# Signalling and evacuating the last feed-forward layer one token tile at a time, with the matching waits of the streamed w3 weights and a re-ordered tail for the final chunk

A Trainium2 kernel in raw Bass, reviewed for correctness before it was run.

## The reference

~~~python
import numpy as np
import jax
import jax.numpy as jnp
def _softmax(x, axis=-1):
    return jax.nn.softmax(x, axis=axis)
def _gelu(x):
    return jax.nn.gelu(x, approximate=True)
def _silu(x):
    return jax.nn.silu(x)
def _sigmoid(x):
    return jax.nn.sigmoid(x)
def _layernorm(x, axis=-1, eps=1e-05):
    m = jnp.mean(x, axis=axis, keepdims=True)
    v = jnp.var(x, axis=axis, keepdims=True)
    return (x - m) / jnp.sqrt(v + eps)
def _scatter_add(tgt, idx, src, axis=0):
    return tgt.at[idx].add(src)
def _segment_sum(src, seg, n):
    return jax.ops.segment_sum(src, seg, n)
kernel_name = 'mk_sandwich_d1_jaxref_r4_e309be'
def setup_inputs(seed: int=0):
    np.random.seed(seed)
    _w = jnp.asarray
    def _L0_attn_setup():
        import jax, jax.numpy as jnp
        import numpy as np
        D_MODEL = 256
        SCALE = float(np.sqrt(D_MODEL))
        key = jax.random.key(seed)
        k1, k2, k3 = jax.random.split(key, 3)
        input_data = jax.random.normal(k1, (4, 512, D_MODEL), dtype=jnp.float32)
        qk = jax.random.normal(k2, (D_MODEL, D_MODEL), dtype=jnp.float32) / SCALE
        ov = jax.random.normal(k3, (D_MODEL, D_MODEL), dtype=jnp.float32) / SCALE
        return {'input_data': input_data, 'qk': qk, 'ov': ov}
    _L0_attn_in = _L0_attn_setup()
    def _L0_ffn_setup():
        import jax, jax.numpy as jnp
        import numpy as np
        D_IN, D_HID = (256, 1024)
        def _ternary(key, shape):
            return jax.random.randint(key, shape, -1, 2).astype(jnp.float32)
        def _tlin(x, w, s):
            return jnp.einsum('bsi,oi->bso', x, w) * s
        key = jax.random.key(seed)
        ks = jax.random.split(key, 12)
        inv = lambda fan: 1.0 / np.sqrt(fan).astype(np.float32)
        return {'x': jax.random.normal(ks[0], (4, 512, D_IN), dtype=jnp.float32), 'w1_w': _ternary(ks[1], (D_HID, D_IN)), 'w1_s': jax.random.uniform(ks[2], (D_HID,), dtype=jnp.float32) * inv(D_IN), 'w2_w': _ternary(ks[3], (D_HID, D_IN)), 'w2_s': jax.random.uniform(ks[4], (D_HID,), dtype=jnp.float32) * inv(D_IN), 'h1_w': _ternary(ks[5], (D_HID, D_HID)), 'h1_s': jax.random.uniform(ks[6], (D_HID,), dtype=jnp.float32) * inv(D_HID), 'h2_w': _ternary(ks[7], (D_HID, D_HID)), 'h2_s': jax.random.uniform(ks[8], (D_HID,), dtype=jnp.float32) * inv(D_HID), 'w3_w': _ternary(ks[9], (D_IN, D_HID)), 'w3_s': jax.random.uniform(ks[10], (D_IN,), dtype=jnp.float32) * inv(D_HID)}
    _L0_ffn_in = _L0_ffn_setup()
    _d = {'L0_attn_input_data': _L0_attn_in['input_data'], 'L0_attn_qk': _L0_attn_in['qk'], 'L0_attn_ov': _L0_attn_in['ov'], 'L0_ffn_w1_w': _L0_ffn_in['w1_w'], 'L0_ffn_w1_s': _L0_ffn_in['w1_s'], 'L0_ffn_w2_w': _L0_ffn_in['w2_w'], 'L0_ffn_w2_s': _L0_ffn_in['w2_s'], 'L0_ffn_h1_w': _L0_ffn_in['h1_w'], 'L0_ffn_h1_s': _L0_ffn_in['h1_s'], 'L0_ffn_h2_w': _L0_ffn_in['h2_w'], 'L0_ffn_h2_s': _L0_ffn_in['h2_s'], 'L0_ffn_w3_w': _L0_ffn_in['w3_w'], 'L0_ffn_w3_s': _L0_ffn_in['w3_s']}
    _x0 = _d['L0_attn_input_data']
    _d['L0_attn_input_data'] = jax.random.normal(jax.random.fold_in(jax.random.key(seed), 1), (8, 512, 256), dtype=_x0.dtype)
    del _x0
    return _d
def reference(L0_attn_input_data, L0_attn_qk, L0_attn_ov, L0_ffn_w1_w, L0_ffn_w1_s, L0_ffn_w2_w, L0_ffn_w2_s, L0_ffn_h1_w, L0_ffn_h1_s, L0_ffn_h2_w, L0_ffn_h2_s, L0_ffn_w3_w, L0_ffn_w3_s):
    def _L0_attn_ref(input_data, qk, ov):
        import jax, jax.numpy as jnp
        import numpy as np
        D_MODEL = 256
        SCALE = float(np.sqrt(D_MODEL))
        S = input_data.shape[1]
        scores = jnp.einsum('bsd,de,bte->bst', input_data, qk, input_data) / SCALE
        causal = jnp.tril(jnp.ones((S, S), dtype=bool))
        scores = jnp.where(causal, scores, -jnp.inf)
        attn = jax.nn.softmax(scores, axis=-1)
        return jnp.einsum('bst,btd,de->bse', attn, input_data, ov)
    def _L0_ffn_ref(x, w1_w, w1_s, w2_w, w2_s, h1_w, h1_s, h2_w, h2_s, w3_w, w3_s):
        import jax, jax.numpy as jnp
        import numpy as np
        D_IN, D_HID = (256, 1024)
        def _ternary(key, shape):
            return jax.random.randint(key, shape, -1, 2).astype(jnp.float32)
        def _tlin(x, w, s):
            return jnp.einsum('bsi,oi->bso', x, w) * s
        h = jax.nn.silu(_tlin(x, w1_w, w1_s)) * _tlin(x, w2_w, w2_s)
        h = jax.nn.gelu(_tlin(h, h1_w, h1_s), approximate=False)
        h = jax.nn.gelu(_tlin(h, h2_w, h2_s), approximate=False)
        return _tlin(h, w3_w, w3_s)
    x = L0_attn_input_data
    x = x + _layernorm(_L0_attn_ref(_layernorm(x, axis=-1), L0_attn_qk, L0_attn_ov), axis=-1)
    x = x + _layernorm(_L0_ffn_ref(_layernorm(x, axis=-1), L0_ffn_w1_w, L0_ffn_w1_s, L0_ffn_w2_w, L0_ffn_w2_s, L0_ffn_h1_w, L0_ffn_h1_s, L0_ffn_h2_w, L0_ffn_h2_s, L0_ffn_w3_w, L0_ffn_w3_s), axis=-1)
    return x
_drawn_inputs = setup_inputs
def setup_inputs(seed=0):
    import zlib
    import numpy as np
    out = dict(_drawn_inputs(seed))
    spreads = {}
    factors = {}
    for name, (base, spread) in spreads.items():
        noise = np.random.default_rng([zlib.crc32(name.encode()), seed]).standard_normal(out[name].shape)
        drawn = base * np.exp(spread * noise) if base else spread * noise
        out[name] = jnp.asarray(drawn.astype(out[name].dtype))
    for name, factor in factors.items():
        out[name] = (out[name] * factor).astype(out[name].dtype)
    return out
~~~

## The kernel before

This version passed the check below.

Parts that the change does not touch are left out, as marked.

~~~python
import concourse.bass as bass
from concourse import mybir
from contextlib import ExitStack
P = 128
def sandwich_kernel(nc, x_in, qk_in, ov_in, w1_in, w2_in, h1_in, h2_in, w3_in,
                    scales_in, w3_scale_in, out):
    fp32, fp32r = mybir.dt.float32, mybir.dt.float32r
    bf16, u16, i32 = mybir.dt.bfloat16, mybir.dt.uint16, mybir.dt.int32
    ALU, ACT, AX = mybir.AluOpType, mybir.ActivationFunctionType, mybir.AxisListType
    CHUNKS, S, D = x_in.shape
    HID = w1_in.shape[1] // (D // P)
    TT = S // P
    DT = D // P
    HT = HID // P
    EPS = 1e-5
    SCORE_SCALE = float(D) ** -0.5
    MASKED = -3.0e38
    BANK = 512
    TRI = [7 * P, 2 * P, 4 * P, 0]
    at = [(nc.sbuf_base + 63) // 64 * 64]
    def place(name, cols, dtype=fp32, over=None):
        offset = at[0] if over is None else over
# ... lines 23 to 27 left out
    W_PARTS = [("w1", w1_in), ("w2", w2_in), ("h1", h1_in), ("h2", h2_in), ("w3", w3_in)]
    W_COLS = sum(src.shape[1] for _, src in W_PARTS)
# ... lines 30 to 33 left out
    PIECE = 2048
    SLOTS = 4 * HT * S // PIECE
    pieces = [(n, src, c) for n, src in W_PARTS for c in range(0, src.shape[1], PIECE)]
    EARLY = SLOTS // 2
    assert len(pieces) <= SLOTS + EARLY
    POOL_PIECES = [1, 3, 8, 9]
    DVE_PIECES = [n for n in range(len(pieces)) if n not in POOL_PIECES]
    DVE_SUMS = [8]
    ACT_SUMS = [n for n in range(len(pieces)) if n not in DVE_SUMS]
    LAYERS = [("w1", "w2"), ("h1",), ("h2",), ("w3",)]
# ... lines 44 to 52 left out
    resid = place("resid", TT * D)[0]
    y_tok, y_at = place("y_tok", TT * D)
    n_tok, n_at = place("n_tok", TT * D)
    probs = place("probs", TT * D, over=n_at)[0]
# ... lines 57 to 60 left out
    GATES = 2 * DT
# ... lines 62 to 82 left out
    NORMS = ["x", "att", "mid", "out"]
# ... lines 84 to 98 left out
    def count_before(some, n):
        return sum(m < n for m in some)
    def col(t, i, n=BANK):
        return t[:, i * n:(i + 1) * n]
    ctx = ExitStack()
    with ctx:
        main = [ctx.enter_context(nc.psum_tensor(f"main{i}", [P, BANK], fp32)) for i in range(4)]
        side = [ctx.enter_context(nc.psum_tensor(f"side{i}", [P, BANK], fp32)) for i in range(4)]
        def sem(name):
            return ctx.enter_context(nc.semaphore(name))
        x_loaded, out_stored = sem("x_loaded"), sem("out_stored")
        dense_loaded, scales_loaded = sem("dense_loaded"), sem("scales_loaded")
        piece_loaded = [sem(f"piece_loaded{i}") for i in range(SLOTS)]
# ... lines 112 to 136 left out
        lo_set = [sem(f"hid{n}_lo_set") for n in range(3)]
        ff_psum, ff_read = sem("ff_psum"), sem("ff_read")
        w3_half_used = sem("w3_half_used")
        out_set = sem("out_set")
        block = ctx.enter_context(nc.Block())
# ... lines 142 to 146 left out
        FLAG_STAGES = [range(0, 1), range(1, len(LAYERS))]
        flag_psum = [main[0], side[2]]
        LAST_SUMS = HT - 3
        def read_flags(eng, flags, stage):
# ... lines 151 to 153 left out
        def wait_piece(eng, n):
            eng.wait_ge(piece_loaded[slot_of(n)], 16 * (n // SLOTS + 1))
        def wait_rounded(eng, n):
            if count_before(POOL_PIECES, n) > 0:
                eng.wait_ge(pool_rounded, count_before(POOL_PIECES, n))
            eng.wait_ge(dve_rounded, count_before(DVE_PIECES, n))
        def wait_summed(eng, n):
            eng.wait_ge(act_summed, count_before(ACT_SUMS, n))
            if count_before(DVE_SUMS, n) > 0:
                eng.wait_ge(dve_summed, count_before(DVE_SUMS, n))
        def round_piece(eng, n, done):
            wait_piece(eng, n)
            name, _, c = pieces[n]
            eng.tensor_copy(w[:, w_first[name] + c:w_first[name] + c + PIECE],
                            piece_slot(n)).then_inc(done, 1)
        @block.sync
        def _(sp):
            def load_x(a):
                if not isinstance(a, int):
                    sp.wait_ge(resid_kept, a)
                sp.dma_start(x_tok[:, :].rearrange("p (j d) -> p j d", j=TT),
                             x_in[a, :, :].rearrange("(j p) d -> p j d", p=P)).then_inc(x_loaded, 16)
            def store(f, parts=1):
                n = TT // parts
                for h in range(parts):
                    sp.wait_ge(out_set, TT * f + (h + 1) * n)
                    sp.dma_start(out[f, h * n * P:(h + 1) * n * P, :].rearrange("(j p) d -> p j d", p=P),
                                 y_tok[:, h * n * D:(h + 1) * n * D].rearrange("p (j d) -> p j d", j=n)
                                 ).then_inc(out_stored, 16)
            load_x(0)
            sp.dma_start(dense_raw[:, 0:DT * D], qk_in).then_inc(dense_loaded, 16)
            sp.dma_start(dense_raw[:, DT * D:2 * DT * D], ov_in).then_inc(dense_loaded, 16)
            sp.dma_start(scales[:, :], scales_in).then_inc(scales_loaded, 16)
            sp.dma_start(w3_scale[:, :], w3_scale_in.partition_broadcast(P)).then_inc(scales_loaded, 16)
            for n, (_, src, c) in enumerate(pieces):
                if n >= SLOTS:
                    wait_rounded(sp, slot_of(n) + 1)
                    wait_summed(sp, slot_of(n) + 1)
                sp.dma_start(piece_slot(n), src[:, c:c + PIECE]).then_inc(piece_loaded[slot_of(n)], 16)
            flags = [sp.alloc_register(f"sp_low_{g}") for g in range(len(LAYERS))]
            def weight_tiles(g, f, wait_for_place, layout):
                with sp.If_ne(flags[g], 0):
                    wait_for_place()
                    for n in range(HT):
                        if n > 0:
                            if g < 3:
                                sp.wait_ge((lin_psum, hid_psum[1], hid_psum[2])[g], HT * f + n)
                            elif n % 4 == 0:
                                sp.wait_ge(ff_psum, 2 * f + n // 4)
                            else:
                                sp.wait_ge(w3_half_used, (2 * TT - 2) * f + n - n // 4)
                        for dst, src in layout(n):
                            sp.dma_start(dst, src).then_inc(w_tile_loaded[g], 16)
            def columns(src, n):
                k = src.shape[1] // HID
                return src.rearrange("p (k o) -> p k o", k=k)[:, :, n * P:(n + 1) * P]
            def weight_tiles_0(a, f):
                def layout(n):
                    return [(n_tok[:, i * DT * P:(i + 1) * DT * P].rearrange("p (k o) -> p k o", k=DT),
                             columns(src, n)) for i, src in enumerate((w1_in, w2_in))]
                def free():
                    if f is None:
                        sp.wait_ge(fT_psum, DT * a + DT)
                    else:
                        sp.wait_ge(ff_psum, 2 * f + 2)
                        sp.wait_ge(fT_psum, DT * a + DT)
                weight_tiles(0, a, free, layout)
            def weight_tiles_123(f, a):
                for g, src in ((1, h1_in), (2, h2_in)):
                    def layout(n):
                        return [(y_tok[:, :].rearrange("p (k o) -> p k o", k=HT), columns(src, n))]
                    def free():
                        sp.wait_ge(out_stored, 16 * f + 16)
                        if g == 2:
                            sp.wait_ge(hid_psum[1], HT * f + HT)
                    weight_tiles(g, f, free, layout)
                def layout(n):
                    half = HT // 2 * D
                    return [(n_tok[:, 0:half], w3_in[:, n % 2 * half:(n % 2 + 1) * half])]
                def free():
                    if a is not None:
                        sp.wait_ge(fT_psum, DT * a + DT)
                weight_tiles(3, f, free, layout)
            read_flags(sp, flags, 0)
            weight_tiles_0(0, None)
            read_flags(sp, flags, 1)
            with sp.Fori(0, CHUNKS - 1) as i:
                load_x(i + 1)
                weight_tiles_123(i, i + 1)
                weight_tiles_0(i + 1, i)
                store(i)
            weight_tiles_123(CHUNKS - 1, None)
            store(CHUNKS - 1, parts=2)
            sp.wait_ge(out_stored, 16 * CHUNKS + 32)
        @block.gpsimd
        def _(pool):
            pool.memset(ident[:, :], 0.0).then_inc(const_set, 1)
            pool.memset(causal[:, :], 0.0).then_inc(const_set, 1)
            pool.memset(ones[:, :], 1.0).then_inc(const_set, 1)
            pool.memset(neg_half[:, :], -0.5).then_inc(const_set, 1)
            pool.memset(wait_here[:, :], 0.0).then_inc(const_set, 1)
            pool.memset(first_counts[:, 0:1], 0.0).then_inc(out_stored, 16)
            pool.memset(first_counts[:, 1:2], 0.0).then_inc(ff_read, TT)
            pool.wait_ge(const_set, 5)
            pool.affine_select(out=ident[:, :], in_=ident[:, :], compare_op=ALU.not_equal, fill=1.0,
                               base=0, pattern=[[-1, P]], channel_multiplier=1).then_inc(const_set, 1)
            pool.affine_select(out=causal[:, :], in_=causal[:, :], compare_op=ALU.is_ge, fill=MASKED,
                               base=0, pattern=[[-1, P]], channel_multiplier=1).then_inc(const_set, 1)
            def roots(n, c):
                for h in range(2):
                    pool.wait_ge(var_eps_set[n], 2 * c + h + 1)
                    half = slice(2 * h, 2 * h + 2)
                    pool.tensor_tensor(rstd[n][:, half], var_eps[n][:, half], neg_half[:, half],
                                       ALU.pow).then_inc(rstd_set[n], 1)
            def body(f, a):
# ... lines 269 to 278 left out
                if f is not None:
                    roots("out", f)
                if f is not None and a is not None:
                    for j in range(TT):
                        pool.wait_ge(normed["out"], TT * f + j + 1)
                        pool.tensor_tensor(col(y_tok, j, D), col(y_tok, j, D), col(resid, j, D),
                                           ALU.add).then_inc(out_set, 1)
            run(pool, body)
        @block.scalar
        def _(act):
# ... lines 289 to 291 left out
            def first_layer(f, o):
                act.wait_ge(gate_psum, HT * f + o + 1)
                if o >= GATES:
                    act.wait_ge(lo_set[0], HT * f + o - GATES + 1)
                act.activation(col(gated, o % GATES), main[2 * (o % 2)][:, :], ACT.Silu,
                               scale=scales[:, o:o + 1]).then_inc(gate_read, 1)
                if o >= 1:
                    first_high(f, o - 1)
            def first_high(f, o):
                act.wait_ge(lin_read, HT * f + o + 1)
                act.activation(col(hid_hi[0], o), col(gated, o % GATES), ACT.Copy).then_inc(hi_set[0], 1)
            def hidden(f, n, o):
                act.wait_ge(hid_psum[n], HT * f + o + 1)
                if o >= 2:
                    act.wait_ge(lo_set[n], HT * f + o - 1)
                elif n == 2:
                    act.wait_ge(lo_set[1], HT * f + HT - 1 + o)
                act.activation(col(hid_new, o % 2), main[o % 4][:, :], ACT.Gelu,
                               scale=scales[:, (n + 1) * HT + o:(n + 1) * HT + o + 1]
                               ).then_inc(gelu_set[n], 1)
# ... lines 312 to 336 left out
            def body(f, a):
                n = 0
                def between(count):
                    nonlocal n
                    if f is None:
                        for _ in range(count):
                            sum_piece(ACT_SUMS[n])
                            n += 1
                def h(layer, *tiles):
                    if f is not None:
                        for o in tiles:
                            hidden(f, layer, o)
                h(1, 0, 1, 2, 3)
# ... lines 350 to 353 left out
                for k in range(DT):
                    high(col(xT_hi, k), side[k][:, :], xT_psum, DT * a + k + 1, xT_hi_set)
                between(2)
                h(1, 4)
                for e in range(DT):
                    high(col(qT_hi, e), side[2 + e][:, :], q_psum, DT * a + e + 1, q_hi_set,
                         scale=SCORE_SCALE)
                h(1, 5)
                for i in range(2):
                    high(col(v_hi, i), side[i][:, :], v_psum, 2 * a + i + 1, v_hi_set)
                between(1)
                h(1, 6)
# ... lines 366 to 381 left out
                for k in range(DT):
                    high(col(fT_hi, k), side[k][:, :], fT_psum, DT * a + k + 1, fT_hi_set)
                between(1)
                for o in range(HT):
                    first_layer(a, o)
                    if o in (1, 3):
                        between(1)
                    if f is None and o == LAST_SUMS + 1:
                        set_flags(1)
                first_high(a, HT - 1)
# ... lines 392 to 396 left out
        def _(dve):
# ... lines 398 to 425 left out
            def x_tile(j):
                return col(x_tok, j, D)
            def n_tile(j):
                return col(n_tok, j, D)
            def y_tile(j):
                return col(y_tok, j, D)
            def norm_x_stats(a):
                dve.wait_ge(x_loaded, 16 * a + 16)
# ... lines 434 to 439 left out
            def first_gated(f, o):
                dve.wait_ge(lin_psum, HT * f + o + 1)
                dve.wait_ge(gate_read, HT * f + o + 1)
                slot = col(gated, o % GATES)
                dve.scalar_tensor_tensor(slot, main[2 * (o % 2) + 1][:, :],
                                         scales[:, HT + o:HT + o + 1], slot,
                                         ALU.mult, ALU.mult).then_inc(lin_read, 1)
            def first_low(f, o):
                low(col(hid_lo[0], o), col(gated, o % GATES), col(hid_hi[0], o), hi_set[0],
                    HT * f + o + 1, lo_set[0])
            def hidden(f, n, o):
                dve.wait_ge(gelu_set[n], HT * f + o + 1)
                dve.tensor_copy(col(hid_hi[n % 2], o), col(hid_new, o % 2)).then_inc(hi_set[n], 1)
                low(col(hid_lo[n % 2], o), col(hid_new, o % 2), col(hid_hi[n % 2], o), hi_set[n],
                    HT * f + o + 1, lo_set[n])
            def row_maxima(a, j):
                bank = side[(j + 2) % 4]
                dve.wait_ge(scores_psum, TT * a + j + 1)
                diag = bank[:, j * P:(j + 1) * P]
                dve.tensor_tensor(diag, diag, causal[:, :], ALU.add).then_inc(masked, 1)
                dve.wait_ge(masked, TT * a + j + 1)
                dve.tensor_reduce(row_max[:, j:j + 1], bank[:, 0:(j + 1) * P], AX.X, ALU.max,
                                  negate=True).then_inc(max_set, 1)
            def probs_low(a, j):
                w = (j + 1) * P
                low(pT_lo[:, TRI[j]:TRI[j] + w], side[(j + 2) % 4][:, 0:w],
                    pT_hi[:, TRI[j]:TRI[j] + w], pT_hi_set, TT * a + j + 1, pT_lo_set)
            def att_tile(j):
                return side[2 + j // 2][:, (j % 2) * D:(j % 2 + 1) * D]
            def norm_att_stats(a, h):
                half = slice(2 * h, 2 * h + 2)
                dve.wait_ge(att_psum, 2 * a + h + 1)
                dve.scalar_tensor_tensor(sum_eps[:, half], row_sum[:, half], EPS, row_sum[:, half],
                                         ALU.mult, ALU.mult).then_inc(sum_eps_set, 1)
                norm_stats("att", a, h, att_tile)
                dve.wait_ge(sum_eps_set, 2 * a + h + 1)
                dve.wait_ge(moments_set["att"], TT * a + 2 * h + 2)
                dve.tensor_tensor(var_eps["att"][:, half], variances("att", h), sum_eps[:, half],
                                  ALU.add).then_inc(var_eps_set["att"], 1)
            def update_x(a, h):
                norm_apply("att", a, h, n_tile, att_tile)
                for j in (2 * h, 2 * h + 1):
                    dve.wait_ge(normed["att"], TT * a + j + 1)
                    dve.tensor_tensor(x_tile(j), x_tile(j), n_tile(j), ALU.add).then_inc(x_updated, 1)
                dve.wait_ge(x_updated, TT * a + 2 * h + 2)
                norm_stats("mid", a, h, x_tile)
                add_eps("mid", a, h)
            def norm_mid_apply(a, h):
                norm_apply("mid", a, h, n_tile, x_tile)
            def read_out(f, h):
                if h == 0:
                    dve.wait_ge(out_stored, 16 * f + 16)
                dve.wait_ge(ff_psum, 2 * f + h + 1)
                for j in (2 * h, 2 * h + 1):
                    dve.tensor_tensor(col(y_tok, j, D), main[2 + h][:, (j % 2) * D:(j % 2 + 1) * D],
                                      w3_scale[:, :], ALU.mult).then_inc(ff_read, 1)
            def norm_out_stats(f, h):
                dve.wait_ge(ff_read, TT * (f + 1) + 2 * h + 2)
                norm_stats("out", f, h, y_tile)
                add_eps("out", f, h)
            def norm_out_apply(f, h):
                norm_apply("out", f, h, y_tile, y_tile)
            def add_resid(f, h):
                for j in (2 * h, 2 * h + 1):
                    dve.wait_ge(normed["out"], TT * f + j + 1)
                    dve.tensor_tensor(y_tile(j), y_tile(j), col(resid, j, D),
                                      ALU.add).then_inc(out_set, 1)
            def keep_resid(f, a):
                if f is not None:
                    dve.wait_ge(out_set, TT * f + TT)
                dve.tensor_copy(resid[:, :], x_tok[:, :]).then_inc(resid_kept, 1)
            def split_dense():
                dve.wait_ge(dense_hi_set, 1)
                dve.tensor_tensor(dense_lo[:, :], dense_raw[:, :], dense_hi[:, :].bitcast(fp32),
                                  ALU.subtract).then_inc(dense_lo_set, 1)
            def body(f, a):
                n = 0
                def between(count):
                    nonlocal n
                    if f is None:
                        for _ in range(count):
                            round_piece(dve, DVE_PIECES[n], dve_rounded)
                            n += 1
                def h(layer, *tiles):
                    if f is not None:
                        for o in tiles:
                            hidden(f, layer, o)
                h(1, 0, 1)
                if a is None:
                    h(1, *range(2, HT))
                    h(2, *range(HT))
                    for i in range(2):
                        read_out(f, i)
                        norm_out_stats(f, i)
                        norm_out_apply(f, i)
                        add_resid(f, i)
                    return
                norm_x_stats(a)
                h(1, 2)
                norm_x_apply(a)
                if f is None:
                    split_dense()
                h(1, 3)
                for k in range(DT):
                    low(col(xT_lo, k), side[k][:, :], col(xT_hi, k), xT_hi_set,
                        DT * a + k + 1, xT_lo_set)
                between(1)
                h(1, 4)
                for e in range(DT):
                    low(col(qT_lo, e), side[2 + e][:, :], col(qT_hi, e), q_hi_set,
                        DT * a + e + 1, q_lo_set, scale=SCORE_SCALE)
                h(1, 5)
                for i in range(2):
                    low(col(v_lo, i), side[i][:, :], col(v_hi, i), v_hi_set, 2 * a + i + 1, v_lo_set)
                    between(1 - i)
                h(1, 6)
                row_maxima(a, 0)
                row_maxima(a, 1)
                h(1, 7)
                row_maxima(a, 2)
                row_maxima(a, 3)
                h(2, 0)
                probs_low(a, 0)
                probs_low(a, 1)
                h(2, 1)
                probs_low(a, 2)
                h(2, 2)
                between(1)
                probs_low(a, 3)
                norm_att_stats(a, 0)
                h(2, 3)
                norm_att_stats(a, 1)
                update_x(a, 0)
                h(2, 4)
                update_x(a, 1)
                norm_mid_apply(a, 0)
                h(2, 5)
                norm_mid_apply(a, 1)
                between(1)
                h(2, 6, 7)
                for k in range(DT):
                    low(col(fT_lo, k), side[k][:, :], col(fT_hi, k), fT_hi_set,
                        DT * a + k + 1, fT_lo_set)
                if f is not None:
                    read_out(f, 0)
                    read_out(f, 1)
                between(1)
                if f is None:
                    for n_sum in DVE_SUMS:
                        wait_piece(dve, n_sum)
                        dve.tensor_reduce(low_sum[:, n_sum:n_sum + 1], low_halves(n_sum), AX.X,
                                          ALU.add).then_inc(dve_summed, 1)
                for o in range(HT):
                    first_gated(a, o)
                    if o > 0:
                        first_low(a, o - 1)
                    if o in (0, 3):
                        between(1)
                    if f is not None:
                        if o == 1:
                            norm_out_stats(f, 0)
                        if o == 2:
                            norm_out_stats(f, 1)
                        if o == 4:
                            norm_out_apply(f, 0)
                        if o == 5:
                            norm_out_apply(f, 1)
                first_low(a, HT - 1)
                keep_resid(f, a)
            dve.wait_ge(const_set, 7)
            run(dve, body)
        @block.tensor
        def _(pe):
            def three_pass(dst, lhs, rhs, start, stop):
                pe.matmul(dst, lhs[0], rhs[0], start=start, stop=False)
                pe.matmul(dst, lhs[0], rhs[1], start=False, stop=False)
                return pe.matmul(dst, lhs[1], rhs[0], start=False, stop=stop)
            def by_float32(dst, activations, weights, lhs_is_weight, start, stop):
                activations = activations.bitcast(fp32)
                lhs, rhs = (weights, activations) if lhs_is_weight else (activations, weights)
                return pe.matmul(dst, lhs, rhs, start=start, stop=stop)
            def keep_clock_up(products):
                for _ in range(products):
                    pe.matmul(main[3][:, 0:P], ident[:, :], ident[:, :])
            def transposes(a, n, done):
                for h in range(2):
                    pe.wait_ge(normed[n], TT * a + 2 * h + 2)
                    for k in range(DT):
                        for j in (2 * h, 2 * h + 1):
                            last = pe.transpose(side[k][:, j * P:(j + 1) * P],
                                                n_tok[:, j * D + k * P:j * D + (k + 1) * P],
                                                ident[:, :])
                        if h == 1:
                            last.then_inc(done, 1)
            def pair(hi, lo, first, cols):
                return hi[:, first:first + cols], lo[:, first:first + cols]
            def queries(a):
# ... lines 637 to 639 left out
                for e in range(DT):
                    for k in range(DT):
                        last = three_pass(side[2 + e][:, :], pair(dense_hi, dense_lo, k * D + e * P, P),
                                          pair(xT_hi, xT_lo, k * S, S), k == 0, k == DT - 1)
                    last.then_inc(q_psum, 1)
            def values(a):
                for t in range(TT):
                    for k in range(DT):
                        last = three_pass(side[t // 2][:, (t % 2) * D:(t % 2 + 1) * D],
                                          pair(xT_hi, xT_lo, k * S + t * P, P),
                                          pair(dense_hi, dense_lo, (DT + k) * D, D),
                                          k == 0, k == DT - 1)
                    if t % 2:
                        last.then_inc(v_psum, 1)
            def scores(a, j):
                if j == 0:
# ... lines 656 to 658 left out
                for k in range(DT):
                    last = three_pass(side[(j + 2) % 4][:, 0:(j + 1) * P],
                                      pair(qT_hi, qT_lo, k * S + j * P, P),
                                      pair(xT_hi, xT_lo, k * S, (j + 1) * P), k == 0, k == DT - 1)
                last.then_inc(scores_psum, 1)
            def probs_transposed(a, j):
                pe.wait_ge(probs_set, TT * a + j + 1)
                for t in range(j + 1):
                    last = pe.transpose(side[(j + 2) % 4][:, t * P:(t + 1) * P],
                                        probs[:, TRI[j] + t * P:TRI[j] + (t + 1) * P], ident[:, :])
                last.then_inc(pT_psum, 1)
            def attend(a, j):
                pe.wait_ge(pT_lo_set, TT * a + j + 1)
                for t in range(j + 1):
                    last = three_pass(side[2 + j // 2][:, (j % 2) * D:(j % 2 + 1) * D],
                                      pair(pT_hi, pT_lo, TRI[j] + t * P, P),
                                      pair(v_hi, v_lo, t * D, D), t == 0, t == j)
                if j % 2:
                    last.then_inc(att_psum, 1)
            def first_layer(f, o, full):
                if full:
                    pe.wait_ge(w_tile_loaded[0], 32 * (HT * f + o + 1))
                for part, name, done in ((0, "w1", gate_psum), (1, "w2", lin_psum)):
                    if o >= 2:
                        pe.wait_ge((gate_read, lin_read)[part], HT * f + o - 1)
                    for k in range(DT):
                        for src in (fT_hi, fT_lo):
                            dst, start, stop = (main[2 * (o % 2) + part][:, :],
                                                k == 0 and src is fT_hi, k == DT - 1 and src is fT_lo)
                            if full:
                                last = by_float32(dst, col(src, k), col(n_tok, part * DT + k, P),
                                                      True, start, stop)
                            else:
                                last = pe.matmul(dst, w_tile(name, k, o * P, P), col(src, k),
                                                 start=start, stop=stop)
                    last.then_inc(done, 1)
            def hidden(f, n, o, full):
                if o >= 4:
                    pe.wait_ge(gelu_set[n], HT * f + o - 3)
                elif n == 2:
                    pe.wait_ge(gelu_set[1], HT * f + o + 5)
                else:
                    pe.wait_ge((gate_read, lin_read)[o % 2], HT * f + HT - 1 + o // 2)
                if full:
                    pe.wait_ge(w_tile_loaded[n], 16 * (HT * f + o + 1))
                for k in range(HT):
                    for src, ready in ((hid_hi, hi_set), (hid_lo, lo_set)):
                        if o == 0:
                            pe.wait_ge(ready[n - 1], HT * f + k + 1)
                        start, stop = k == 0 and src is hid_hi, k == HT - 1 and src is hid_lo
                        x = col(src[(n - 1) % 2], k)
                        if full:
                            last = by_float32(main[o % 4][:, :], x, col(y_tok, k, P), True,
                                                  start, stop)
                        else:
                            last = pe.matmul(main[o % 4][:, :], w_tile(f"h{n}", k, o * P, P), x,
                                             start=start, stop=stop)
                last.then_inc(hid_psum[n], 1)
            def last_layer(f, j, full):
                if j % 2 == 0:
                    pe.wait_ge(gelu_set[2], HT * f + HT - 1 + j // 2)
                for k in range(HT):
                    if full and k % (HT // 2) == 0:
                        pe.wait_ge(w_tile_loaded[3], 16 * (HT * f + 2 * j + k // (HT // 2) + 1))
                    for src, ready in ((hid_hi, hi_set), (hid_lo, lo_set)):
                        if j == 0:
                            pe.wait_ge(ready[2], HT * f + k + 1)
                        dst = main[2 + j // 2][:, (j % 2) * D:(j % 2 + 1) * D]
                        start, stop = k == 0 and src is hid_hi, k == HT - 1 and src is hid_lo
                        x = src[0][:, k * S + j * P:k * S + (j + 1) * P]
                        if full:
                            last = by_float32(dst, x, col(n_tok, k % (HT // 2), D), False,
                                                  start, stop)
                        else:
                            last = pe.matmul(dst, x, w_tile("w3", k, 0, D), start=start, stop=stop)
                    if full and (k == HT // 2 - 1 or (k == HT - 1 and j % 2 == 0)):
                        last.then_inc(w3_half_used, 1)
                if j % 2:
                    last.then_inc(ff_psum, 1)
            def either(flag, pieces):
                with pe.If_eq(flag, 0):
                    pieces(False)
                with pe.Else():
                    pieces(True)
            flags = [pe.alloc_register(f"pe_low_{g}") for g in range(len(LAYERS))]
            def sum_low_sums(stage):
                for g in FLAG_STAGES[stage]:
                    mine = [n for n, piece in enumerate(pieces) if piece[0] in LAYERS[g]]
                    wait_summed(pe, mine[-1] + 1)
                    for n in mine:
                        last = pe.matmul(flag_psum[stage][0:1, g:g + 1], ones[:, :],
                                         low_sum[:, n:n + 1], start=n == mine[0], stop=n == mine[-1])
                last.then_inc(low_sum_psum, 1)
            def body(f, a):
                def layer_0(full):
                    for o in range(HT):
                        if o == 1:
                            pe.wait_ge(ff_read, TT * a + TT)
                        first_layer(a, o, full)
                        if f is None and o == LAST_SUMS:
                            sum_low_sums(1)
                def layer_1(full):
                    def h(*tiles):
                        if f is not None:
                            for o in tiles:
                                hidden(f, 1, o, full)
                    h(0, 1, 2, 3)
                    if a is None:
                        h(4, 5, 6, 7)
                        return
                    transposes(a, "x", xT_psum)
                    if f is None:
                        keep_clock_up(8)
                    h(4)
                    queries(a)
                    h(5)
                    values(a)
                    h(6)
                    scores(a, 0)
                    scores(a, 1)
                    h(7)
                    scores(a, 2)
                    scores(a, 3)
                def layer_2(full):
                    def h(*tiles):
                        if f is not None:
                            for o in tiles:
                                hidden(f, 2, o, full)
                    h(0)
                    if a is None:
# ... lines 789 to 801 left out
                    h(*range(4, HT))
                def layer_3(full):
                    for j in range(TT):
                        last_layer(f, j, full)
                if f is None:
                    layer_1(False)
# ... lines 808 to 830 left out
def kernel(L0_attn_input_data, L0_attn_qk, L0_attn_ov, L0_ffn_w1_w, L0_ffn_w1_s, L0_ffn_w2_w,
# ... lines 832 to 855 left out
    args = [nc.dram_tensor(f"in_{n}", a.shape, mybir.dt.from_np(a.dtype), kind="ExternalInput").ap()
            for n, a in arrays.items()]
    shape = arrays["x"].shape
    out = nc.dram_tensor("out", shape, mybir.dt.float32, kind="ExternalOutput").ap()
# ... lines 860 to 863 left out
~~~

## The change

The last layer now announces each of its TT = 4 token tiles through `ff_psum` when that tile's accumulation is complete, instead of announcing a pair of tiles. The vector engine's `read_out` takes a list of tiles and scales each into `y_tok` as it arrives. In the final chunk, where nothing else fills the engine, the read-outs are interleaved with the output norm to shorten the tail. The waits that protect the streamed w3 tiles are rewritten for the new counts, and `w3_half_used` now marks only the first half of each token tile.

~~~diff
--- before.py
+++ after.py
@@ -197,12 +197,12 @@
                     for n in range(HT):
                         if n > 0:
                             if g < 3:
                                 sp.wait_ge((lin_psum, hid_psum[1], hid_psum[2])[g], HT * f + n)
-                            elif n % 4 == 0:
-                                sp.wait_ge(ff_psum, 2 * f + n // 4)
+                            elif n % 2 == 0:
+                                sp.wait_ge(ff_psum, TT * f + n // 2)
                             else:
-                                sp.wait_ge(w3_half_used, (2 * TT - 2) * f + n - n // 4)
+                                sp.wait_ge(w3_half_used, TT * f + n // 2 + 1)
                         for dst, src in layout(n):
                             sp.dma_start(dst, src).then_inc(w_tile_loaded[g], 16)
             def columns(src, n):
                 k = src.shape[1] // HID
@@ -214,9 +214,9 @@
                 def free():
                     if f is None:
                         sp.wait_ge(fT_psum, DT * a + DT)
                     else:
-                        sp.wait_ge(ff_psum, 2 * f + 2)
+                        sp.wait_ge(ff_psum, TT * f + TT)
                         sp.wait_ge(fT_psum, DT * a + DT)
                 weight_tiles(0, a, free, layout)
             def weight_tiles_123(f, a):
                 for g, src in ((1, h1_in), (2, h2_in)):
@@ -485,14 +485,14 @@
                 norm_stats("mid", a, h, x_tile)
                 add_eps("mid", a, h)
             def norm_mid_apply(a, h):
                 norm_apply("mid", a, h, n_tile, x_tile)
-            def read_out(f, h):
-                if h == 0:
-                    dve.wait_ge(out_stored, 16 * f + 16)
-                dve.wait_ge(ff_psum, 2 * f + h + 1)
-                for j in (2 * h, 2 * h + 1):
-                    dve.tensor_tensor(col(y_tok, j, D), main[2 + h][:, (j % 2) * D:(j % 2 + 1) * D],
+            def read_out(f, *tiles):
+                for j in tiles:
+                    if j == 0:
+                        dve.wait_ge(out_stored, 16 * f + 16)
+                    dve.wait_ge(ff_psum, TT * f + j + 1)
+                    dve.tensor_tensor(y_tile(j), main[2 + j // 2][:, (j % 2) * D:(j % 2 + 1) * D],
                                       w3_scale[:, :], ALU.mult).then_inc(ff_read, 1)
             def norm_out_stats(f, h):
                 dve.wait_ge(ff_read, TT * (f + 1) + 2 * h + 2)
                 norm_stats("out", f, h, y_tile)
@@ -527,13 +527,17 @@
                 h(1, 0, 1)
                 if a is None:
                     h(1, *range(2, HT))
                     h(2, *range(HT))
-                    for i in range(2):
-                        read_out(f, i)
-                        norm_out_stats(f, i)
-                        norm_out_apply(f, i)
-                        add_resid(f, i)
+                    read_out(f, 0, 1)
+                    norm_out_stats(f, 0)
+                    read_out(f, 2)
+                    norm_out_apply(f, 0)
+                    read_out(f, 3)
+                    norm_out_stats(f, 1)
+                    add_resid(f, 0)
+                    norm_out_apply(f, 1)
+                    add_resid(f, 1)
                     return
                 norm_x_stats(a)
                 h(1, 2)
                 norm_x_apply(a)
@@ -580,10 +584,9 @@
                 for k in range(DT):
                     low(col(fT_lo, k), side[k][:, :], col(fT_hi, k), fT_hi_set,
                         DT * a + k + 1, fT_lo_set)
                 if f is not None:
-                    read_out(f, 0)
-                    read_out(f, 1)
+                    read_out(f, *range(TT))
                 between(1)
                 if f is None:
                     for n_sum in DVE_SUMS:
                         wait_piece(dve, n_sum)
@@ -730,12 +733,11 @@
                             last = by_float32(dst, x, col(n_tok, k % (HT // 2), D), False,
                                                   start, stop)
                         else:
                             last = pe.matmul(dst, x, w_tile("w3", k, 0, D), start=start, stop=stop)
-                    if full and (k == HT // 2 - 1 or (k == HT - 1 and j % 2 == 0)):
+                    if full and k == HT // 2 - 1:
                         last.then_inc(w3_half_used, 1)
-                if j % 2:
-                    last.then_inc(ff_psum, 1)
+                last.then_inc(ff_psum, 1)
             def either(flag, pieces):
                 with pe.If_eq(flag, 0):
                     pieces(False)
                 with pe.Else():
~~~

## The check

The check is the build for the chip, then a run in the instruction-level simulator with its race detector on. The run must end, and the outputs must be finite and agree with the reference within bounds. The ways it can end:

A. it passes
B. a data race: two accesses to the same memory (SBUF, PSUM or DRAM) that nothing orders, a PSUM bank conflict among them
C. a semaphore race: a wait that different increments can meet, or an increment or clear that is not ordered with a wait and can change what the wait sees
D. deadlock or hang: instructions wait on each other for ever, whether the build finds the cycle, the simulator stops, or the run times out
E. NaN or inf turns up in an output or on the way
F. wrong values: finite, but they differ from the reference by more than the check allows
G. a read of memory that was never written or still holds another tile's data, or an access out of bounds
H. the build refuses the kernel: no space, an operand or instruction that the hardware rules do not allow, or a check of the builder such as low-precision accumulation
I. the chip stops the program with an error

## The review, before the run

**PSUM banks of the last layer (greatest risk).** `main[i]` is `[P, BANK]` fp32, which is 512 columns and exactly one 2 KiB bank. The PE writes `main[2 + j // 2][:, (j % 2) * D:(j % 2 + 1) * D]`. Tiles 0 and 1 therefore share `main[2]` at columns 0–255 and 256–511, and tiles 2 and 3 share `main[3]`. All 128 partitions are involved.

Before the change, `if j % 2: last.then_inc(ff_psum, 1)` released a bank only when both tiles were finished. Now `last.then_inc(ff_psum, 1)` runs for every j. `read_out` for j = 0 passes at `TT * f + 1` and reads `main[2][:, 0:256]`.

After that increment the PE goes straight on to j = 1. The `gelu_set[2]` wait applies only to even j and the `ready[2]` waits only to j == 0. With low flags clear, j = 1 is 2·HT = 16 matmuls into `main[2][:, 256:512]` with nothing between them and the DVE read. The w3 tile waits of the full path do not order them either.

The same happens for j = 2 against j = 3 in `main[3]`. The byte ranges are disjoint, but the bank and all four quadrants are the same. The Trainium skill's PSUM page says that a TensorE write and a VectorE read in one bank and quadrant collide even on disjoint columns, and asks for semaphores per bank.

The window is real. In the tail the DVE is waiting when tile 0 completes, while the PE has 16 matmuls of 256 columns ahead of it.

The surrounding code keeps to whole banks. `v_psum` and `att_psum` are raised only on odd t or j, and `low` waits for the scalar engine's `high` on the same bank. The new read-out is the exception.

**Accumulation bits.** The `start` matmul of tile 1 clears written-bits over the bank but leaves tile 0's finished data. This is unchanged and safe.

**`ff_psum` counts.** There are four increments per chunk in both branches. The visible waits are `TT * f + j + 1`, `TT * f + TT` and `TT * f + n // 2`, and all agree. For w3 tile n = 2j, the count `TT*f + j` means tile j−1 is finished, so `n_tok` may be refilled.

**`w3_half_used` counts.** There is one increment per j at k = 3, so four per chunk. Tile n = 2j+1 waits for `TT*f + j + 1`, the first half of j. n = 1, 3, 5, 7 give 1, 2, 3, 4, which is correct. Flags do not change between chunks, so the totals do not drift.

**`ff_read`.** There are still four increments per chunk on top of the initial TT. `norm_out_stats(f, 0)` follows reads 0 and 1, and `norm_out_stats(f, 1)` follows read 3. The PE's `ff_read` wait at o == 1 still protects `main[2]` and `main[3]` from the next first layer.

**Tail order.** Stats 0, apply 0, stats 1, apply 1 keep their relative order. Pool's `roots("out", f)` needs only the variances, each set before the corresponding apply. `add_resid(f, 0)` gives the two `out_set` counts for the first half store, and `add_resid(f, 1)` gives the rest. No cycle appears.

**`y_tok` reuse.** j = 0 still waits for `out_stored`. `ff_psum` also implies that the hidden-layer matmuls reading streamed weights from `y_tok` are done. Writes of tiles 2 and 3 are disjoint from the norm of tiles 0 and 1.

**Numerics, shapes, build.** The same multiply on the same slices remains, with one PSUM input per vector instruction. No instruction form is new.

**Least trust.** The per-tile `ff_psum` increment, taken with two tiles per bank in `read_out`. A pass would require the checker to compare PSUM accesses only by bytes.

A 0.26, B 0.66, C 0.02, D 0.02, E 0.005, F 0.01, G 0.01, H 0.01, I 0.005

Forecast: B

## The result

The version failed with a data race.

~~~text
PsumBankConflict: PSUM bank conflict (core 0): DVE READ(main2) and the earlier PE WRITE(main2) both use PSUM bank 2, partitions 0-31, and nothing orders them: the earlier instruction is PE instruction #635 and engine DVE is only synchronized with PE instructions through #619. Two engines may not access one 2048-byte PSUM bank within the same 32-partition quadrant at the same time, reads included and whether or not their bytes overlap (here partitions 0-127 on PE and 0-127 on DVE): the bank is one single-ported RAM per partition and the hardware does not arbitrate. On trn2 the NEFF runs to completion and NRT reports TRAINIUM_NC_ERROR_TYPE_PSUM_COLLISION (NRT_EXEC_COMPLETED_WITH_ERR, code 1004), a colliding read can return corrupted data and a colliding Activation or DVE write is mostly dropped; measured for every pairing of a PE write, an Activation read or write and a DVE read or write in one block, clean across quadrants and across banks. Order the two with a semaphore wait, or put them on different banks. (neuron-cc's scheduler fences such pairs, in a pass concourse does not run; Tile serializes the accesses to each PSUM bank.)
Prior Instruction I-2997 :  PE Matmult out=[dt.float32@main2_set+256:[[512, 128], [1, 256]]] in=[dt.float32r@w_49_set+22272:[[22528, 128], [1, 256]], dt.float32r@hid0_lo_54_set+3712:[[4096, 128], [1, 128]]] start_tensor_calc=False stop_tensor_calc=True tile_size=(128, 128) tile_position=(0, 0)  update:S[ff_psum]++1
Current Instruction I-1279 : DVE TensorTensor wait:S[ff_psum]>=R[DVE_tmp_1276] out=[dt.float32@y_tok_60_set:[[1024, 128], [1, 256]]] in=[dt.float32@main2_set:[[512, 128], [1, 256]], dt.float32@w3_scale_77_set:[[256, 128], [1, 256]]] op=AluOpType.mult  update:S[ff_read]++1
~~~

## The repair

A later version passed the same check. Against the failing version:

~~~diff
--- before.py
+++ after.py
@@ -98,18 +98,19 @@
         return piece_slot(n).bitcast(u16).rearrange("p (n two) -> p n two", two=2)[:, :, 0]
     def count_before(some, n):
         return sum(m < n for m in some)
     def col(t, i, n=BANK):
         return t[:, i * n:(i + 1) * n]
     ctx = ExitStack()
     with ctx:
         main = [ctx.enter_context(nc.psum_tensor(f"main{i}", [P, BANK], fp32)) for i in range(4)]
         side = [ctx.enter_context(nc.psum_tensor(f"side{i}", [P, BANK], fp32)) for i in range(4)]
+        out_bank = [side[2], side[3], main[2], main[3]]
         def sem(name):
             return ctx.enter_context(nc.semaphore(name))
         x_loaded, out_stored = sem("x_loaded"), sem("out_stored")
         dense_loaded, scales_loaded = sem("dense_loaded"), sem("scales_loaded")
         piece_loaded = [sem(f"piece_loaded{i}") for i in range(SLOTS)]
         w_tile_loaded = [sem(f"w_tile{g}_loaded") for g in range(len(LAYERS))]
         const_set, dense_hi_set, dense_lo_set = sem("const_set"), sem("dense_hi_set"), sem("dense_lo_set")
         pool_rounded, dve_rounded = sem("pool_rounded"), sem("dve_rounded")
         act_summed, dve_summed = sem("act_summed"), sem("dve_summed")
@@ -485,20 +486,20 @@
                 norm_stats("mid", a, h, x_tile)
                 add_eps("mid", a, h)
             def norm_mid_apply(a, h):
                 norm_apply("mid", a, h, n_tile, x_tile)
             def read_out(f, *tiles):
                 for j in tiles:
                     if j == 0:
                         dve.wait_ge(out_stored, 16 * f + 16)
                     dve.wait_ge(ff_psum, TT * f + j + 1)
-                    dve.tensor_tensor(y_tile(j), main[2 + j // 2][:, (j % 2) * D:(j % 2 + 1) * D],
-                                      w3_scale[:, :], ALU.mult).then_inc(ff_read, 1)
+                    dve.tensor_tensor(y_tile(j), out_bank[j][:, 0:D], w3_scale[:, :],
+                                      ALU.mult).then_inc(ff_read, 1)
             def norm_out_stats(f, h):
                 dve.wait_ge(ff_read, TT * (f + 1) + 2 * h + 2)
                 norm_stats("out", f, h, y_tile)
                 add_eps("out", f, h)
             def norm_out_apply(f, h):
                 norm_apply("out", f, h, y_tile, y_tile)
             def add_resid(f, h):
                 for j in (2 * h, 2 * h + 1):
                     dve.wait_ge(normed["out"], TT * f + j + 1)
@@ -712,27 +713,27 @@
                         x = col(src[(n - 1) % 2], k)
                         if full:
                             last = by_float32(main[o % 4][:, :], x, col(y_tok, k, P), True,
                                                   start, stop)
                         else:
                             last = pe.matmul(main[o % 4][:, :], w_tile(f"h{n}", k, o * P, P), x,
                                              start=start, stop=stop)
                 last.then_inc(hid_psum[n], 1)
             def last_layer(f, j, full):
-                if j % 2 == 0:
-                    pe.wait_ge(gelu_set[2], HT * f + HT - 1 + j // 2)
+                if j >= 2:
+                    pe.wait_ge(gelu_set[2], HT * f + HT - 3 + j)
                 for k in range(HT):
                     if full and k % (HT // 2) == 0:
                         pe.wait_ge(w_tile_loaded[3], 16 * (HT * f + 2 * j + k // (HT // 2) + 1))
                     for src, ready in ((hid_hi, hi_set), (hid_lo, lo_set)):
                         if j == 0:
                             pe.wait_ge(ready[2], HT * f + k + 1)
-                        dst = main[2 + j // 2][:, (j % 2) * D:(j % 2 + 1) * D]
+                        dst = out_bank[j][:, 0:D]
                         start, stop = k == 0 and src is hid_hi, k == HT - 1 and src is hid_lo
                         x = src[0][:, k * S + j * P:k * S + (j + 1) * P]
                         if full:
                             last = by_float32(dst, x, col(n_tok, k % (HT // 2), D), False,
                                                   start, stop)
                         else:
                             last = pe.matmul(dst, x, w_tile("w3", k, 0, D), start=start, stop=stop)
                     if full and k == HT // 2 - 1:
                         last.then_inc(w3_half_used, 1)
~~~

## Which parts matter

Each of these was run through the same check:

- only the part of the repair at lines 107 to 107 (from `def sem(name):`) of the failing version: failed with a data race, as before
- only the part of the repair at lines 721 to 722 (from `if j % 2 == 0:`) of the failing version: failed with a data race ("PsumBankConflict: PSUM bank conflict (core 0): PE WRITE(main2) and the earlier Activation READ(main2) both use PSUM bank 2, partitions 0-31, and nothing orders them: the earlier instruction is Activation instruction #74 and engine PE is only synchronized with Activation instructions through #73. Two engines may not access one 2048-byte PSUM bank within the same 32-partition quadrant at the same time, reads included and whether or not their bytes overlap (here partitions 0-127 on Activation and 0-127 on PE): the bank is one single-ported RAM per partition")
- the repair without its part at lines 494 to 495 (from `dve.tensor_tensor(y_tile(j), main[2 + j // 2][:, (j % 2) * D:(j % 2 + `) of the failing version: failed with a data race, as before
- the repair without its part at lines 721 to 722 (from `if j % 2 == 0:`) of the failing version: passed the check
- the repair without its part at lines 729 to 729 (from `dst = main[2 + j // 2][:, (j % 2) * D:(j % 2 + 1) * D]`) of the failing version: failed with a data race ("PsumBankConflict: PSUM bank conflict (core 0): PE WRITE(main2) and the earlier Activation READ(main2) both use PSUM bank 2, partitions 0-31, and nothing orders them: the earlier instruction is Activation instruction #74 and engine PE is only synchronized with Activation instructions through #73. Two engines may not access one 2048-byte PSUM bank within the same 32-partition quadrant at the same time, reads included and whether or not their bytes overlap (here partitions 0-127 on Activation and 0-127 on PE): the bank is one single-ported RAM per partition")

## Why

**The fault.** `dst = main[2 + j // 2][:, (j % 2) * D:(j % 2 + 1) * D]` puts two token tiles in one PSUM bank. A tile is D = 256 fp32 columns and a bank is 512, so tiles 0 and 1 share `main[2]`, and tiles 2 and 3 share `main[3]`.

That layout was older. It was safe because `ff_psum` rose only on odd j, when both halves of a bank were complete. The change dropped the `if j % 2:` condition and gave `read_out` the wait `dve.wait_ge(ff_psum, TT * f + j + 1)`. The DVE may now read tile 0 while nothing holds the PE back from tile 1 in the same bank.

**How the message comes about.** The DVE instruction writes `y_tok` at offset 0 and reads `main2` at offset 0, so it is `read_out` for j = 0. The PE instruction writes `main2_set+256` and reads `hid0_lo` at 3712 = 7·512 + 128, so k = 7 and j = 1. It is the last matmul of tile 1, and it carries the increment of `ff_psum`.

The DVE is synchronized with the PE "only" through #619, and the conflicting write is #635. The difference is 16, which is 2·HT, the number of matmuls in one tile. So #619 is the last matmul of tile 0, the one whose increment the DVE waited for. All of tile 1 is unordered with the read. The bytes are disjoint, but the bank and the partitions are the same.

**What removes it.** The repair defines `out_bank = [side[2], side[3], main[2], main[3]]` and uses it in two places: `dst = out_bank[j][:, 0:D]` in `last_layer` and `out_bank[j][:, 0:D]` in `read_out`. Each tile then has a bank to itself, so reading tile j while tile j + 1 is written touches two banks. This is a cure, because the overlap remains but is now on separate banks. The definition alone still fails as before, and the repair without the `read_out` part also fails with a data race.

Reuse of the two borrowed banks is partly visible in the code. The PE's wait `pe.wait_ge(ff_read, TT * a + TT)` at o == 1 comes after all four reads of the previous chunk, and before the next `queries` write `side[2 + e]`. What orders the attention reads of `side[2]` and `side[3]` before the last layer writes them runs through omitted lines. There only the passing run speaks.

**What is not needed.** The new gate, `if j >= 2:` with `HT * f + HT - 3 + j`, is not part of the cure: the repair without it passes. It lets tile 0 start before the last Gelus have read `main[2]` and `main[3]`, which is sound only once tile 0 has left `main[2]`. Tile 1 comes after tile 0's `ready[2]` waits, which already follow every Gelu of the chunk. Applied alone, or with the old `dst` kept, it creates a different conflict. The first matmuls of tile 0 then write `main[2]` with no wait for the Activation read of hidden tile o = 6 (6 % 4 = 2).

The rewritten waits of the streamed weights on `ff_psum` and `w3_half_used`, and the re-ordered tail, stay in the passing version, so the cure did not need to touch them.

**Not settled.** The message does not name the chunk. The DVE's wait value is a register, which fits a looped trip better than the tail, but `run` is left out. Returning to one `ff_psum` increment per pair, with its waits, should also remove the conflict: the version before the change did so and passed, but together with the rest of the change it was not run.

## On a chip

It can do harm on a chip. The Trainium skill's page "PSUM — Partial Sum Buffer" reports that a TensorE write and a VectorE read in one bank and quadrant raise `PSUM_COLLISION` (status 1004) even on disjoint columns, and that colliding reads mostly return wrong data; the tool message agrees on the collision and says that such a read can return corrupted data. Whether the two overlap on a given run depends on timing that nothing shown measures.

## The review in hindsight

The forecast was right, and for the right reason. The deciding step was to work out the bank of each tile from `main[2 + j // 2]` and then ask what the PE does after the new increment: "j = 1 is 2·HT = 16 matmuls into `main[2][:, 256:512]` with nothing between them and the DVE read." The tool's gap, 635 − 619 = 16, is the same number. Checking the neighbours helped too: `v_psum` and `att_psum` rise only on odd tiles, so the old code released whole banks.

One detail differs from the report. The review illustrated the window with the tail, where the DVE sits waiting. The reported instruction waits on `S[ff_psum]>=R[DVE_tmp_1276]`, a register value, which points rather to the looped body. There `read_out(f, *range(TT))` follows the `fT` work. The missing order is the same in both places, so the argument did not depend on it.

## What to carry to other kernels

When a change signals more finely than before, list what else lives in the PSUM bank being released, not only the bytes of the finished piece. A consumer on another engine may start on some columns of a bank only if the producer cannot be writing other columns of it, in the same 32-partition quadrants, at the same time; give each separately released piece its own bank, or release the whole bank. When tiles move to other banks, check again every wait that guarded the old bank and every earlier access to the new one: here the relaxed gate passed with the new banks and made a fresh conflict with the old ones.
